# A change to a kernel

A Trainium2 kernel in raw Bass for eight cores. Each change is traced through the code before it is run; then its result is given, and at the end why.

## The inputs

From the reference program:

~~~python
kernel_name = 'mk_seq_postln_d1_jaxref_2048_489fbf'
def setup_inputs(seed: int = 0):
    np.random.seed(seed)
    _w = jnp.asarray
    def _L0_attn_setup():
        import jax, jax.numpy as jnp
        import numpy as np
        B, S, H = (4, 2048, 2048)
        key = jax.random.key(seed)
        k1, k2, k3 = jax.random.split(key, 3)
        xav_qkv = float(np.sqrt(6.0 / (H + 3 * H)))
        xav_out = float(np.sqrt(6.0 / (H + H)))
        return {'hidden_states': jax.random.normal(k1, (B, S, H), dtype=jnp.float32), 'w_qkv': jax.random.uniform(k2, (3 * H, H), minval=-xav_qkv, maxval=xav_qkv, dtype=jnp.float32), 'b_qkv': jnp.zeros((3 * H,), dtype=jnp.float32), 'w_out': jax.random.uniform(k3, (H, H), minval=-xav_out, maxval=xav_out, dtype=jnp.float32), 'b_out': jnp.zeros((H,), dtype=jnp.float32)}
    _L0_attn_in = _L0_attn_setup()
    def _L0_ffn_setup():
        import jax, jax.numpy as jnp
        import numpy as np
        B, S, D, H = (8, 4096, 2048, 5120)
        def ternarize_weight(w):
            abs_mean = jnp.maximum(jnp.mean(jnp.abs(w)), 1e-05)
            thr = 0.7 * abs_mean
            one = jnp.ones((), dtype=w.dtype)
            q = jnp.where(w > thr, one, jnp.where(w < -thr, -one, jnp.zeros((), dtype=w.dtype)))
            return w + jax.lax.stop_gradient(q * abs_mean - w)
        key = jax.random.key(seed)
        k1, k2, k3 = jax.random.split(key, 3)
        x = jax.random.normal(k1, (B, S, D), dtype=jnp.float32)
        w_fc = jax.random.normal(k2, (H, D), dtype=jnp.float32) / np.sqrt(D).astype(np.float32)
        w_proj = jax.random.normal(k3, (D, H), dtype=jnp.float32) / np.sqrt(H).astype(np.float32)
        return {'x': x, 'w_fc': w_fc, 'w_proj': w_proj}
    _L0_ffn_in = _L0_ffn_setup()
    _d = {
        "L0_attn_hidden_states": _L0_attn_in["hidden_states"],
        "L0_attn_w_qkv": _L0_attn_in["w_qkv"],
        "L0_attn_b_qkv": _L0_attn_in["b_qkv"],
        "L0_attn_w_out": _L0_attn_in["w_out"],
        "L0_attn_b_out": _L0_attn_in["b_out"],
        "L0_ffn_w_fc": _L0_ffn_in["w_fc"],
        "L0_ffn_w_proj": _L0_ffn_in["w_proj"],
    }
    _x0 = _d["L0_attn_hidden_states"]
    _d["L0_attn_hidden_states"] = jax.random.normal(jax.random.fold_in(jax.random.key(seed), 1), (8, 2048, 2048), dtype=_x0.dtype)
    del _x0
    return _d
~~~

## The kernel

This version passes the check below. Parts that the changes do not touch are left out, as marked.

~~~python
import contextlib
import numpy as np
import concourse.bass as bass
import concourse.mybir as mybir
from concourse.bass_utils import run_bass_kernel_spmd
F32 = mybir.dt.float32
BF16 = mybir.dt.bfloat16
FP16 = mybir.dt.float16
FP8 = mybir.dt.float8e4
AL = mybir.AluOpType
AF = mybir.ActivationFunctionType
AX = mybir.AxisListType
KB = 1024
ENGINES = ("sync", "gpsimd", "scalar", "vector", "tensor")
ENGSEM = {"vector": "sV", "scalar": "sA", "gpsimd": "sG", "tensor": "sP"}
ORDER = (1, 6, 7, 5, 2, 3, 4)
BANK = {1: 0, 2: 0, 6: 1, 5: 1, 3: 1, 7: 2, 4: 2}
OPENS = (1, 6, 7)
SLICED = (1, 2, 4, 5, 7, 6, 3)
# ... lines 20 to 24 left out
class Prog:
    def __init__(self, nc):
        self.nc = nc
        self.queue = {e: [] for e in ENGINES}
        self.total = {}
    def op(self, eng, fn, waits=(), mark=True):
        tok = None
        waits = list(waits)
        if mark:
            sem = ENGSEM[eng]
            n = self.total.get(sem, 0)
            if eng != "tensor" and n > 1:
                waits.append((sem, n - 1))
            self.total[sem] = n + 1
            tok = (sem, n + 1)
        self.queue[eng].append((fn, [t for t in waits if t is not None],
                                (tok[0], 1) if mark else None))
        return tok
    def dma(self, eng, out, in_, sem, waits=()):
        self.total[sem] = self.total.get(sem, 0) + 16
        self.queue[eng].append((lambda e: e.dma_start(out=out, in_=in_),
                                [t for t in waits if t is not None], (sem, 16)))
        return (sem, self.total[sem])
    def finalize(self):
        nc = self.nc
        handles = {}
        with contextlib.ExitStack() as stack:
            for name in self.total:
# ... lines 53 to 71 left out
def build_core():
# ... lines 73 to 93 left out
    y1s = scratch("y1s", [2, 7, 128, 8192])
# ... lines 95 to 102 left out
    def region(name, off, size):
        assert off + size <= AREA, (name, off)
        ap = nc.alloc_sbuf_tensor_at(name, [128, size // 2], BF16, offset=base + off).ap()
        regions.append((off, size, ap))
    def at(off, n, dt, of=None):
        size = 4 if dt == F32 else 1 if dt == FP8 else 2
        for r_off, r_size, ap in regions:
            if of is not None and of != r_off:
                continue
            if r_off <= off and off + n * size <= r_off + r_size:
                part = ap[:, (off - r_off) // 2:(off - r_off + n * size) // 2]
                return part if dt == BF16 else part.bitcast(dt)
        raise AssertionError((off, n))
# ... lines 116 to 132 left out
    RM0 = 192 * KB
# ... lines 134 to 138 left out
    for k in range(2):
        region("cp%d" % k, SRCP0 + 8 * KB * k, 8 * KB)
    region("sums", SUM0, 8 * KB)
    region("stg", STG0, 16 * KB)
    region("rm", RM0, 12 * KB)
    pb = [nc.alloc_psum_tensor("pb%d" % i, [128, 512], F32).ap() for i in range(8)]
    P = Prog(nc)
    P.op("gpsimd", lambda e: e.memset(idn, 0.0))
    t_idn = P.op("gpsimd", lambda e: e.affine_select(
        out=idn, in_=idn, compare_op=AL.not_equal, fill=1.0, base=0,
        pattern=[[-1, 128]], channel_multiplier=1), waits=[("sG", P.total["sG"])])
# ... lines 150 to 161 left out
    def stage_store(i, n, outs_ins, waits, held=()):
        toks = None
        for out, in_ in outs_ins:
            toks = P.dma("gpsimd", out, in_, "dG%d" % i, waits=waits)
        for k in range(i, i + n):
            stage_free[k] = [toks] + list(held)
        return toks
    def all_stages():
        return [t for free in stage_free for t in free]
    def engines_now():
        return [(x, P.total[x]) for x in ("sV", "sA", "sG")]
    ready = {}
    done = set()
    def stored(key, tok):
        have = ready.setdefault(key, {})
        have[tok[0]] = max(have.get(tok[0], 0), tok[1])
    def when(key):
        assert key in done, key
        return list(ready[key].items())
    sums = [at(SUM0 + 2 * KB * i, 512, F32) for i in range(4)]
    sum_half = [at(SUM0 + KB * i, 256, F32) for i in range(4)]
    def stage_place(kind, width, hi_dt, key, store_aps, parts=2):
        def place(p):
            i, free = stage_take()
            raw = STG0 + 2 * KB * i
            if kind == "A":
                vh = at(raw, 1024, hi_dt).rearrange("p (a h c) -> p a h c", a=parts, h=2)[:, :, 0, :]
                vl = at(raw, 1024, BF16).rearrange("p (a h c) -> p a h c", a=parts, h=2)[:, :, 1, :]
            else:
                vh = at(raw, 2 * width, hi_dt)[:, 0:width]
                vl = at(raw, 2 * width, BF16)[:, width:2 * width]
            def commit(t):
                stored(key, stage_store(i, 1, store_aps(p, at(raw, 2 * width, BF16)), [t]))
            return vh, vl, free, commit
        return place
    def pieces(src, toks, kind, place, buf, split=False):
        (s11, s12, s21, s22), (t11, t12, t21, t22) = src, toks
# ... lines 199 to 250 left out
    def run_all(gen):
        try:
            while True:
                next(gen)
        except StopIteration as e:
            return e.value
    def to_b(dst, kt):
        def aps(p, sl):
            return [(dst[p - 1, :, kt * 1024:(kt + 1) * 1024], sl)]
        return aps
    def to_a_tokens(dst, kt):
        def aps(p, sl):
            return [(dst[:, p - 1, :, kt * 512:(kt + 1) * 512].rearrange("q p c -> p q c"),
                     sl.rearrange("p (q c) -> p q c", q=2))]
        return aps
    def to_a_rows(dst, kt):
        def aps(p, sl):
            return [(dst[:, p - 1, :, kt * 256:(kt + 1) * 256].rearrange("j p c -> p j c"),
                     sl.rearrange("p (j c) -> p j c", j=4))]
        return aps
    srcp = [at(SRCP0 + 8 * KB * i, 2048, F32) for i in range(2)] + [at(RM0 + 4 * KB, 2048, F32)]
    srcp_free = [[], []]
    srcp_pos = [0]
    class Task:
# ... lines 275 to 279 left out
        def load(self):
# ... lines 281 to 289 left out
        def start(self):
            self.load()
# ... lines 292 to 296 left out
    def task_step():
        t = tasks[0]
        if t.gen is None:
            t.start()
            if len(tasks) > 1 and tasks[1].loaded is None and (
                    tasks[1].src_wait is None or tasks[1].src_wait in done):
                if srcp_free[srcp_pos[0]] is not None:
                    tasks[1].load()
# ... lines 305 to 319 left out
    def ensure(key):
        while key not in done:
            assert tasks, key
            task_step()
    def prep_body(kind, key, store_aps):
        def body(i, tok):
            t = yield from pieces(blocks_of(i), [tok] * 4, kind,
                                  stage_place(kind, 512, BF16, key, store_aps), sums)
            return [t, (ENGSEM["scalar"], P.total["sA"])]
        return body
    def prep_task(kind, src, key, store_aps, last, eng="gpsimd"):
        return Task([key] if last else [], src, prep_body(kind, key, store_aps), load_eng=eng)
    def x_tasks():
        return [prep_task("B", xt_in[1, kt], ("x", 1), to_b(xs, kt), kt == 7) for kt in range(8)]
    def wo_tasks(ob):
        return [prep_task("B", wo_in[ob, kt], ("wo", ob), to_b(wos[ob], kt), kt == 7)
                for kt in range(8)]
    def abs_task(src, c, key):
# ... lines 338 to 343 left out
        return Task([key] if key else [], src, body)
    abs_tok = [None]
    misc_free = [[], []]
    thr_tok = [None, None]
    def tern_stats(w):
# ... lines 349 to 351 left out
        def part2():
            t1 = P.op("tensor", lambda e: e.matmul(
                pb[7][:, 0:1], ones, col(CABS + w), start=True, stop=True),
                waits=[t, t_const] + misc_free[1])
            t2 = P.op("vector", lambda e: e.tensor_scalar(
                col(CMEAN + w), pb[7][:, 0:1], INV_N, EPS, op0=AL.mult, op1=AL.max), waits=[t1])
            misc_free[1] = [t2]
            P.op("vector", lambda e: e.tensor_single_scalar(
                col(CTHR + w), col(CMEAN + w), 0.7, op=AL.mult), waits=[t2])
            t3 = P.op("vector", lambda e: e.tensor_single_scalar(
                col(CNTHR + w), col(CMEAN + w), -0.7, op=AL.mult), waits=[t2])
            thr_tok[w] = t3
            if w == 1:
                t4 = P.op("vector", lambda e: e.tensor_tensor(
                    col(CS), col(CMEAN), col(CMEAN), op=AL.mult), waits=[t2])
                t5 = P.op("vector", lambda e: e.tensor_tensor(
                    col(CS), col(CS), col(CMEAN + 1), op=AL.mult), waits=[t4])
                thr_tok[1] = t5
        later(2, part2)
    def tern_task(w, src, key, kind, dst_q, last):
        def body(i, tok):
            a, fa = stage_take()
            q = at(STG0 + 2 * KB * a, 2048, FP8)
# ... lines 375 to 379 left out
            s = at(STG0 + 2 * KB * b, 2048, FP8)
# ... lines 381 to 394 left out
            stored(key, stage_store(a, 1, [(dst_q[0], q.rearrange("p (r c) -> p r c", r=4))], [t2], [t5]))
            stored(key, stage_store(b, 1, [(dst_q[1], s.rearrange("p (r c) -> p r c", r=4))], [t5]))
            yield 6.0
            return [t2]
        return Task([key] if last else [], src, body)
    def tern_fc(quad, kg):
        d = fcs[quad][:, :, kg * 512:(kg + 1) * 512]
        return tern_task(0, wfc_in[quad, kg], ("fc", quad), "A",
                         (d[0:4].rearrange("r p c -> p r c"), d[4:8].rearrange("r p c -> p r c")),
                         kg == 3)
    def tern_pr(db, kt):
        d = prs[db][:, :, kt * 512:(kt + 1) * 512]
        return tern_task(1, wpr_in[db, kt], ("pr", db), "B",
# ... lines 408 to 411 left out
    def later(n, fn):
        deferred.append((unit_no[0] + n, fn))
# ... lines 414 to 419 left out
    rm = [at(RM0, 1024, F32), at(RM0 + 4 * KB, 1024, F32)]
    racc = at(RM0 + 8 * KB, 1024, F32)
# ... lines 422 to 426 left out
    def softmax_task(qb, kt):
        def body(i, tok):
# ... lines 429 to 438 left out
            else:
                g = P.op("gpsimd", lambda e: e.tensor_tensor(
                    racc, racc, e0[:, 0:1024], op=AL.add), waits=[t, ("sG", P.total["sG"])])
# ... lines 442 to 445 left out
            t2 = yield from pieces((c[0], c[2], c[1], c[3]), [t] * 4, "A", stage_place(
                "A", 512, FP16, ("e", qb), to_a_tokens(es[qb], kt)), sums)
            if kt == 7:
                later(3, lambda: row_sums(qb, g))
            return [t2, g, (ENGSEM["scalar"], P.total["sA"])]
        return Task([("e", qb)] if kt == 7 else [], ss[qb, kt], body, src_wait=("s", qb))
    def row_sums(qb, g):
        t = None
        for c in range(8):
            t = P.op("tensor", lambda e, c=c: e.matmul(
                pb[6][:, c:c + 1], racc[:, 128 * c:128 * (c + 1)], ones[:, 0:1],
                start=True, stop=True), waits=([g] + misc_free[0]) if c == 0 else (),
                mark=(c == 7))
        racc_free[0] = [t]
        t2 = P.op("vector", lambda e: e.reciprocal(col(RINV + 8 * qb, 8), pb[6][:, 0:8]), waits=[t])
        misc_free[0] = [t2]
        rinv_tok[qb] = t2
        done.add(("rinv", qb))
    def max_part1(qb):
        t = None
        for c in range(8):
            b = 6 + c // 4
            t = P.op("tensor", lambda e, c=c, b=b: e.transpose(
                pb[b][:, 128 * (c % 4):128 * (c % 4 + 1)], rm[qb][:, 128 * c:128 * (c + 1)], idn),
                waits=[rm_tok[qb], t_idn] + misc_free[b - 6], mark=(c % 4 == 3))
            if c % 4 == 3:
                m = P.op("vector", lambda e, b=b, c=c: e.tensor_reduce(
                    col(MCOL + 4 * (b - 6), 4), pb[b].rearrange("p (c k) -> p c k", c=4),
                    axis=AX.X, op=AL.max), waits=[t])
                misc_free[b - 6] = [m]
        for c in range(8):
            m = P.op("vector", lambda e, c=c: e.tensor_single_scalar(
                racc[:, 128 * c:128 * (c + 1)], idn, col(MCOL + c), op=AL.mult),
                waits=[m, t_idn] + racc_free[0] if c == 0 else ())
        later(2, lambda: max_part2(qb, m, t))
    def max_part2(qb, m, tp):
        toks = []
        for b in (6, 7):
            t = P.op("tensor", lambda e, b=b: e.matmul(
                pb[b], ones, racc[:, 512 * (b - 6):512 * (b - 5)], start=True, stop=True),
                waits=[m, t_const] + misc_free[b - 6])
            t2 = P.op("scalar", lambda e, b=b: e.copy(
                rm[qb][:, 512 * (b - 6):512 * (b - 5)], pb[b]), waits=[t, tp])
            misc_free[b - 6] = [t2]
            toks.append(t2)
        racc_free[0] = [t]
        mb_tok[qb] = toks
        n = sum(1 for x in tasks if x.loaded is not None)
        tasks[n:n] = [softmax_task(qb, kt) for kt in range(8)]
    bslots16 = {p: B0 + 16 * KB * i for i, p in enumerate(ORDER)}
    srce = [[at(SRCE0 + 8 * KB * g + 2 * KB * i, 512, F32) for i in range(4)] for g in range(2)]
    srce_all = [at(SRCE0 + 8 * KB * g, 2048, F32) for g in range(2)]
    srce_free = [[], []]
    bank_ok = {}
    state = [dict(), dict()]
    def cadd(p, g, tok, c, bias):
        s = state[g]
        x, y, w = pb[3 * g], pb[3 * g + 1], pb[3 * g + 2]
# ... lines 504 to 510 left out
        if p == 1:
            s["t1"] = P.op("scalar", lambda e: e.copy(c[1], x), waits=[tok] + srce_free[g])
            bank_ok[(g, 0)] = [s["t1"]]
        elif p == 6:
            s["u2"] = add3(c[2], y, b1, c[1], [tok, s["t1"]] + srce_free[g])
            bank_ok[(g, 1)] = [s["u2"]]
        elif p == 7:
            s["p7"] = tok
        elif p == 5:
            t = add3(c[3], y, b1, c[1], [tok])
            bank_ok[(g, 1)] = [t]
            s["c22"] = P.op("vector", lambda e: e.tensor_tensor(c[3], w, c[3], op=AL.add),
                            waits=[t, s["p7"]])
            bank_ok[(g, 2)] = [s["c22"]]
        elif p == 3:
            s["c12"] = add3(c[1], y, b0, c[1], [tok])
            bank_ok[(g, 1)] = [s["c12"]]
        elif p == 4:
            s["c21"] = P.op("vector", lambda e: e.tensor_tensor(c[2], w, c[2], op=AL.add),
                            waits=[tok])
            bank_ok[(g, 2)] = [s["c21"]]
    def c11_copy(g, tok, c, bias):
        s = state[g]
        if bias:
            s["c11"] = P.op("scalar", lambda e: e.activation(
                c[0], pb[3 * g], AF.Identity, bias=bias[0]), waits=[tok, t_bqkv])
        else:
            s["c11"] = P.op("scalar", lambda e: e.copy(c[0], pb[3 * g]), waits=[tok])
        bank_ok[(g, 0)] = [s["c11"]]
    def to_operand(kind, key, place, bias_of=None):
        def run(p, g, tok):
# ... lines 542 to 544 left out
            if p == 2:
                c11_copy(g, tok, c, bias)
            if p == 4:
                s = state[g]
                toks = [s["c11"], s["c12"], s["c21"], s["c22"]]
                o = (0, 1, 2, 3) if kind == "B" else (0, 2, 1, 3)
                t = run_all(pieces([c[i] for i in o], [toks[i] for i in o], kind,
                                   stage_place(kind, 512, BF16, key, place(g)), sums))
                srce_free[g] = [t, (ENGSEM["scalar"], P.total["sA"])]
        return run
    def to_scores(qb, kt_of, first):
        def run(p, g, tok):
            c = srce[g]
            cadd(p, g, tok, c, None)
            if p == 2:
                c11_copy(g, tok, c, None)
            if p == 4:
                s = state[g]
                a = srce_all[g]
                toks = [s["c11"], s["c12"], s["c21"], s["c22"]]
                t = P.dma("gpsimd", ss[qb, kt_of(g)], a, "dS%d" % g, waits=toks)
                stored(("s", qb), t)
                if first and g == 0:
                    m = P.op("vector", lambda e: e.tensor_tensor(
                        rm[qb], a[:, 0:1024], a[:, 1024:2048], op=AL.max), waits=toks + rm_guard)
                else:
                    m = P.op("vector", lambda e: e.tensor_tensor(
                        rm[qb], rm[qb], a[:, 0:1024], op=AL.max), waits=toks + [rm_tok[qb]])
# ... lines 573 to 577 left out
    yt = [[at(SRCP0 + 4 * KB * (2 * g + i), 1024, F32) for i in range(2)] for g in range(2)]
    yt_free = [[[], []], [[], []]]
    bout_t = at(SUM0 + 4 * KB, 1024, F32)
# ... lines 581 to 585 left out
    def row_scale(rt, rs, nmr):
# ... lines 587 to 591 left out
        t = P.op("vector", lambda e: e.scalar_tensor_tensor(
            col(nmr + rt), col(MV), -1.0, col(rs + rt), op0=AL.mult, op1=AL.mult), waits=[t])
# ... lines 594 to 599 left out
    def to_rows(tile_of, scale_of, c_waits, finish):
        def run(p, g, tok):
# ... lines 602 to 604 left out
            def fold(i, j, ap, t):
                y = tile_of(g, i, j)
                return P.op("vector", lambda e: e.scalar_tensor_tensor(
                    y, ap, scale_of(g, i), y, op0=AL.mult, op1=AL.add), waits=[t] + c_waits(g, i))
            if p == 2:
                t = fold(0, 0, pb[3 * g], tok)
                bank_ok[(g, 0)] = [t]
# ... lines 612 to 621 left out
    def out_step(qb, qh, ob):
        loaded = {}
        got = {}
        def begin():
            if qh == 0 and qb == 0:
                bout_tok[0] = P.dma("gpsimd", bout_t, bout_in[:, ob * 1024:(ob + 1) * 1024], "dD",
                                    waits=bout_free[0])
            for g in range(2):
                for i in range(2):
                    r0 = rows_of(qb, i, 2 * qh + g)
# ... lines 632 to 634 left out
        def begin2():
            for g in range(2):
                for i in range(2):
                    loaded[(g, i)] = P.op("vector", lambda e, g=g, i=i: e.tensor_tensor(
                        yt[g][i], yt[g][i], bout_t, op=AL.add),
                        waits=[loaded[(g, i)], bout_tok[0]])
            bout_free[0] = [loaded[(1, 1)]]
        def finish(g, i, j, t):
            jt = 2 * qh + g
            rt = qb * 8 + i * 4 + jt
            stats(rt, 2 * ob + j, yt[g][i][:, 512 * j:512 * (j + 1)], t)
            got[(g, i)] = got.get((g, i), 0) + 1
            if got[(g, i)] == 2:
                r0 = rows_of(qb, i, jt)
                t = P.dma("gpsimd", yraw[r0:r0 + 128, ob * 1024:(ob + 1) * 1024], yt[g][i],
                          "dW%d%d" % (g, i), waits=[t])
                yt_free[g][i] = [t, bn_tok[rt]]
                stored(("y", qb, qh), t)
                if ob == 1:
                    ln1_tok[rt] = row_scale(rt, RS1, NMR1)
                    if (g, i) == (1, 1):
                        done.add(("y", qb, qh))
                        later(2, lambda: add_y1t(qb, qh))
        run = to_rows(lambda g, i, j: yt[g][i][:, 512 * j:512 * (j + 1)], lambda g, i: col(RINV + qb * 8 + i * 4 + 2 * qh + g),
# ... lines 659 to 674 stand in the diff
        v = yin[i].rearrange("p (r i c) -> p r i c", r=4, i=2)
        for r in range(4):
            r0 = rows_of(sb, r // 2, 2 * qh + r % 2)
            src = yraw[r0:r0 + 128, :].rearrange("p (i c) -> p i c", i=2)[
                :, :, 128 * kt:128 * kt + 128]
            y["tok"] = P.dma("sync", v[:, r], src, "dI%d" % i,
                             waits=(yin_free[i] + when(("y", sb, qh))) if r == 0 else ())
    def y1t_norm(y):
        t = yin[y["slot"]]
        for r in range(4):
            rt = y["sb"] * 8 + (r // 2) * 4 + 2 * y["qh"] + r % 2
            y["ok"] = P.op("scalar", lambda e, r=r, rt=rt: e.activation(
                t[:, 256 * r:256 * (r + 1)], t[:, 256 * r:256 * (r + 1)], AF.Identity,
                bias=col(NMR1 + rt), scale=col(RS1 + rt)), waits=[y["tok"], ln1_tok[rt]])
    def y1t_turn(y):
        sb, qh, kt = y["sb"], y["qh"], y["kt"]
        key = ("y1", sb)
        v = yin[y["slot"]].rearrange("p (r i c) -> p r i c", r=4, i=2)
        pt = None
        for i in range(2):
            for r in range(4):
# ... lines 696 to 727 stand in the diff
                task_step()
    def to_hidden(sb, quad):
        def run(p, g, tok):
            c = srce[g]
# ... lines 732 to 742 stand in the diff
                act(1, "c12")
            elif p == 4:
                act(2, "c21")
                t = run_all(pieces([c[0], c[2], c[1], c[3]],
                                   [s["c11"], s["c21"], s["c12"], s["c22"]], "A", stage_place(
                                       "A", 512, BF16, ("h", sb),
                                       to_a_rows(hs[sb], 2 * quad + g), 4), sums))
                srce_free[g] = [t, (ENGSEM["scalar"], P.total["sA"])]
        return run
    SRCE2 = 162 * KB
    zt_off = [178 * KB + 2 * KB * k for k in range(7)] + [140 * KB]
    zt_free = [[[] for _ in range(4)] for _ in range(2)]
    a2_off = (192 * KB, 152 * KB, 120 * KB)
    B2_AT = [10 * KB * k for k in range(12)] + [142 * KB, 130 * KB]
    def ffn2_step(sb, jt):
        loaded = {}
        got = [0, 0]
        def begin():
            for i in range(2):
                r0 = rows_of(sb, i, jt)
                for k in range(4):
                    loaded[(i, k)] = P.dma("gpsimd", zt[i][k], yraw[r0:r0 + 128, 512 * k:512 * (k + 1)],
                                           "dZ%d%d" % (i, k), waits=zt_free[i][k])
        def begin2():
# ... lines 767 to 800 left out
    srce2 = [[at(SRCE2 + 8 * KB * g + 2 * KB * k, 512, F32) for k in range(4)] for g in range(2)]
    zt = [[at(zt_off[4 * i + k], 512, F32) for k in range(4)] for i in range(2)]
    b2 = {(p, d): at(B2_AT[2 * i + d], 10240, FP8) for i, p in enumerate(ORDER) for d in range(2)}
    a2 = [at(a2_off[k], 5120, BF16) for k in range(3)]
    regions[:] = main_regions
    steps = []
    def full_a(slot, g, kt, hl, dt=BF16):
        return at(slot, 4096, dt)[:, kt * 512 + hl * 256 + g * 128:kt * 512 + hl * 256 + g * 128 + 128]
    def full_b(slot, kt, hl, dt=BF16):
        return at(slot, 8192, dt)[:, kt * 1024 + hl * 512:kt * 1024 + hl * 512 + 512]
    def step(kind, akey, asrc, bkey, bsrc, run, begin=None, begin2=None, budget=0.0, y1t=0,
             ahi=BF16, bhi=BF16, after=None):
        steps.append(dict(kind=kind, akey=akey, asrc=asrc, bkey=bkey, bsrc=bsrc, run=run,
                          begin=begin, begin2=begin2, budget=budget, y1t=y1t, ahi=ahi, bhi=bhi, after=after))
    def bias_cols(quad):
        return lambda g: (bqkv[:, 4 * quad + g:4 * quad + g + 1],
                          bqkv[:, 4 * quad + 2 + g:4 * quad + 2 + g + 1])
    for qb in range(2):
        for sb in range(2):
            for qh in range(2):
                last = (sb, qh) == (1, 1)
                def after(qb=qb):
                    done.add(("s", qb))
                    later(3, lambda: max_part1(qb))
                step("full", ("k", sb), lambda p, sb=sb, qh=qh: ks[sb, qh, p - 1], ("q", qb),
                     lambda p, qb=qb: qs[qb, p - 1],
                     to_scores(qb, lambda g, sb=sb, qh=qh: sb * 4 + qh * 2 + g, (sb, qh) == (0, 0)),
                     budget=6.0, after=after if last else None)
    for ob in range(2):
        for sb in range(2):
            for qh in range(2):
                last = (sb, qh) == (1, 1)
                step("full", ("v", sb), lambda p, sb=sb, qh=qh: vs[sb, qh, p - 1], ("wo", ob),
                     lambda p, ob=ob: wos[ob, p - 1],
                     to_operand("B", ("u", ob),
                                lambda g, ob=ob, sb=sb, qh=qh: to_b(us[ob], sb * 4 + qh * 2 + g)),
                     budget=6.0, after=(lambda ob=ob: done.add(("u", ob))) if last else None)
    for ob in range(2):
        for qb in range(2):
            for qh in range(2):
                begin, begin2, run = out_step(qb, qh, ob)
                step("full", ("e", qb), lambda p, qb=qb, qh=qh: es[qb, qh, p - 1], ("u", ob),
                     lambda p, ob=ob: us[ob, p - 1], run, begin=begin, begin2=begin2,
                     budget=0.0, y1t=1.4 if ob else 0, ahi=FP16)
# ... lines 845 to 851 stand in the diff
        for jt in range(4):
            begin, begin2, run = ffn2_step(sb, jt)
            step("pr", ("h", sb), lambda p, sb=sb, jt=jt: hs[sb, jt, p - 1], ("pr", 1),
                 lambda p: None, run, begin=begin, begin2=begin2)
    n_abs = [(wfc_in[q, k], 4 * q + k) for q in range(10) for k in range(4)] + \
        [(wpr_in[d, k], 40 + 20 * d + k) for d in range(2) for k in range(20)]
    def abs_group(w):
        return [abs_task(src, c, ("abs", w) if c == 40 * w + 39 else None)
                for src, c in n_abs[40 * w:40 * w + 40]]
    def stats_task(w):
        def body(i, tok):
            tern_stats(w)
            yield 0.5
            return []
        return Task([], None, body)
    background = [(t, 7.6) for t in x_tasks()]
    background += [(t, 1.5) for t in abs_group(0)] + [(stats_task(0), 0.0)]
    background += [(t, 7.6) for t in wo_tasks(0)]
    background += [(t, 1.5) for t in abs_group(1)] + [(stats_task(1), 0.0)]
    background += [(t, 7.6) for t in wo_tasks(1)]
    background += [(tern_fc(q, k), 6.0) for q in range(10) for k in range(4)]
    groups = [(sb, quad, g) for sb in range(2) for quad in range(12) for g in range(2)]
    cell_at = [[A0 + 2 * KB * i for i in range(7)],
               [A0 + 14 * KB + 2 * KB * i for i in range(5)] + [RM0, RM0 + 2 * KB]]
    acell = [{p: at(cell_at[j][i], 1024, BF16) for i, p in enumerate(SLICED)} for j in range(2)]
# ... lines 877 to 881 left out
    def weight_gen(n, i, tok):
# ... lines 883 to 888 left out
        return pieces(src, [tok] * 4, "A", place, sum_tiles("A", src, sums[0]), split=True)
    def tokens_gen(kt, i, tok, buf, free):
        def place(p):
            slot = bslots16[p]
            def commit(t):
                bpiece[(p, kt)] = t
            return full_b(slot, kt, 0), full_b(slot, kt, 1), free, commit
        src = blocks_of(i)
        return pieces(src, [tok] * 4, "B", place, buf)
# ... lines 898 to 900 left out
    for n in range(4 * len(groups) // 2):
        spare = min(spare + (4.5 if n % 2 else 3.0), 12.0)
        mine = []
        while background and spare > 0 and n > 2:
            t, cost = background.pop(0)
            spare -= cost
            mine.append(t)
        per_unit.append(mine)
        order += [("t", t) for t in mine if t.src is not None]
        if n + 2 < 2 * len(groups):
            order.append(("w", n + 2))
    loaded_raw = []
    def raw_ahead(k):
        while len(loaded_raw) < min(k, len(order)):
            kind, x = order[len(loaded_raw)]
            src = xt_in[0, x] if kind == "x" else x.src if kind == "t" else None
            if kind == "w":
                sb, quad, g = groups[x // 2]
                src = wqkv_in[quad, g, x % 2]
            i = len(loaded_raw) % 3
            loaded_raw.append((i, P.dma("sync", srcp[i], src, "dR%d" % i, waits=raw_free[i])))
# ... lines 922 to 927 left out
    def raw_done(i, toks):
        raw_free[i] = toks
        raw_ahead(next_raw[0] + 2)
    def last_ops():
        return [("sV", P.total["sV"]), ("sA", P.total["sA"])]
    set_free = [[], []]
    raw_ahead(3)
    for kind, x in order[:10]:
        i, tok = raw_next()
        if kind == "x":
            run_all(tokens_gen(x, i, tok, srce[x % 2], set_free[x % 2]))
            set_free[x % 2] = last_ops()
        else:
            run_all(weight_gen(x, i, tok))
# ... lines 942 to 944 left out
    def load_half(src, key, p, half, tok):
        t = P.dma("sync", at(bslots16[p] + 8 * KB * half, 4096, BF16),
                  src[:, 4096 * half:4096 * (half + 1)], "d%s%d" % ("BH"[half], p),
                  waits=[tok] + when(key))
# ... lines 949 to 951 left out
    def run_pending():
        while pending:
            c, toks, kind, key, aps, end = pending.pop(0)
            o = (0, 1, 2, 3) if kind == "B" else (0, 2, 1, 3)
            src = [c[0][i] for i in o]
            t = run_all(pieces(src, [toks[i] for i in o], kind, stage_place(kind, 512, BF16, key, aps),
                               sum_tiles(kind, src, sums[1])))
            srce_free[c[1]] = [t, ("sA", P.total["sA"])]
            if end:
                done.add(key)
    for n in range(2 * len(groups)):
        unit_no[0] = n - 2 * len(groups)
        run_deferred()
        sb, quad, g = groups[n // 2]
        half = n % 2
        for p in SLICED:
            ops = []
            slot = bslots16[p]
            for k in range(4):
# ... lines 971 to 974 left out
                if k == 0:
                    w.append(cell_ok[(n, p)])
                    if half == 0:
                        w += bank_of_free.get(p, [])
                ops += [(ah, full_b(slot, kt, 0), w), (ah, full_b(slot, kt, 1), ()),
                        (al, full_b(slot, kt, 0), ())]
            for k, (lhs, rhs, w) in enumerate(ops):
                t = P.op("tensor", lambda e, lhs=lhs, rhs=rhs, p=p, go=(half == 0 and k == 0),
                         end=(half == 1 and k == 11): e.matmul(
                             pb[p - 1], lhs, rhs, start=go, stop=end, skip_group_check=True),
                         waits=w, mark=(k == 11))
            used[(n, p)] = t
        if sb == 0 and quad == 11 and g == 1:
# ... lines 988 to 993 left out
        for t in per_unit[n]:
            i, tok = raw_next() if t.src is not None else (None, None)
            free = run_all(t.body(i, tok))
# ... lines 997 to 1004 left out
        if half == 0:
            if gen:
                run_all(gen)
# ... lines 1008 to 1013 left out
        b0 = bqkv[:, 4 * quad + g:4 * quad + g + 1]
        b1 = bqkv[:, 4 * quad + 2 + g:4 * quad + 3 + g]
        def add(out, p, b, x, waits):
            if b is None:
                return P.op("vector", lambda e: e.tensor_tensor(out, pb[p - 1], x, op=AL.add),
                            waits=[u[p]] + waits)
            return P.op("vector", lambda e: e.scalar_tensor_tensor(
                out, pb[p - 1], b, x, op0=AL.add, op1=AL.add), waits=[u[p], t_bqkv] + waits)
        t1 = P.op("scalar", lambda e, c=c: e.copy(c[1], pb[0]), waits=[u[1]] + free)
# ... lines 1023 to 1025 left out
        c11 = add(c[0], 2, b0, c[1], [t1] + free)
        bank_of_free[2] = [c11]
# ... lines 1028 to 1039 left out
        if gen:
            run_all(gen)
# ... lines 1042 to 1044 left out
        kq = quad % 4
        if quad < 4:
            kind, key, aps = "B", ("q", sb), to_b(qs[sb], 2 * kq + g)
        elif quad < 8:
            kind, key, aps = "A", ("k", sb), to_a_tokens(ks[sb], 2 * kq + g)
        else:
            kind, key, aps = "A", ("v", sb), to_a_tokens(vs[sb], 2 * kq + g)
        pending.append(((c, cs), (c11, c12, c21, c22), kind, key, aps, kq == 3 and g == 1))
    run_pending()
    pe_end = ("sP", P.total["sP"])
    for g in range(2):
        for b in range(3):
            bank_ok[(g, b)] = bank_of_free[3 * g + b + 1]
    misc_free[0] = list(bank_of_free[7])
    srcp_free[:] = raw_free[:2]
    rm_guard[:] = raw_free[2] + [pe_end]
    racc_free[0] = raw_free[2] + [pe_end]
    tasks.extend(t for t, _ in background)
    late = []
    late_credit = [0.0]
    def late_loads():
        for t in late[:2]:
            i = srcp_pos[0]
            if t.loaded is None and srcp_free[i] is not None:
                srcp_pos[0] ^= 1
                t.loaded = (i, P.dma("sync", srcp[i], t.src, "dT%d" % i, waits=srcp_free[i]),
                            unit_no[0])
                srcp_free[i] = None
    def late_step():
        late_loads()
        t = late.pop(0)
        i, tok, _ = t.loaded
# ... lines 1077 to 1083 stand in the diff
        while late and us > 0 and late_credit[0] > 0 and unit_no[0] - late[0].loaded[2] >= 3:
            late_credit[0] -= 6.0
            late_step()
    units = [(i, n) for i in range(len(steps)) for n in range(7)]
    cell_free = [[used[(2 * len(groups) - 2, SLICED[-1])]] for _ in range(3)]
    cell_free += [[pe_end] for _ in range(3)]
    chunks = []
    ring = ring2 = 0
    for u, (i, n) in enumerate(units):
        s = steps[i]
        p = ORDER[n]
        if s["kind"] == "full":
            ring = (ring + ring % 2) % 6
            chunks.append((u, 0, [ring, ring + 1], A0 + 4 * KB * ring, 4096, 0, 3))
            ring = (ring + 2) % 6
        elif s["kind"] == "fc":
            chunks.append((u, 0, [ring], A0 + 4 * KB * ring, 2048, 0, 6))
            ring = (ring + 1) % 6
        else:
            k = 6 + ring2 % 3
            ring2 += 1
            chunks.append((u, 0, [k], k - 6, 5120, 0, 3))
    cell_free += [[] for _ in range(3)]
    cell_busy = [False] * 8 + [True]
    chunk_of = {}
    for x in chunks:
        chunk_of.setdefault(x[0], []).append(x)
    next_chunk = [0]
    chunk_tok = {}
    def load_chunks(u):
        while next_chunk[0] < len(chunks):
            cu, c, cells, off, n, part, look = chunks[next_chunk[0]]
            if cu > u + look or any(cell_busy[k] for k in cells):
# ... lines 1117 to 1123 left out
            src = s["asrc"](ORDER[m])
            waits = [t for k in cells for t in cell_free[k]] + when(s["akey"])
            chunk_tok[(cu, c)] = P.dma(
                "sync", a2[off] if s["kind"] == "pr" else at(off, n, FP8 if s["kind"] == "fc" else BF16),
# ... lines 1128 to 1132 left out
    b_free = {p: [used[(2 * len(groups) - 1, p)]] for p in ORDER}
    def load_b(i, p):
        s = steps[i]
        ensure_any(s["bkey"])
        b_tok[p] = [P.dma("sync", at(bslots16[p], 8192, BF16), s["bsrc"](p), "dB%d" % p,
                          waits=b_free.get(p, []) + when(s["bkey"]))]
    def load_b2(k, waits):
        p, d = ORDER[k // 2], k % 2
        b_tok[(p, d)] = [P.dma("sync", b2[(p, d)], prs[d, TERN_B[p]], "dP%d" % k,
                               waits=waits + when(("pr", d)))]
    def product(u):
        i, n = units[u]
        s = steps[i]
        p = ORDER[n]
        opens = p in OPENS
        toks = [None, None]
        parts = chunk_of[u]
        for x in parts:
            _, c, cells, off, width, part, _ = x
            for g in range(2):
# ... lines 1153 to 1160 left out
                elif s["kind"] == "fc":
                    bo = bslots16[p]
                    for kt in range(8):
                        a = at(off, 2048, FP8)[:, kt * 256 + g * 128:kt * 256 + g * 128 + 128]
                        ops += [(a, full_b(bo, kt, 0, s["bhi"])), (a, full_b(bo, kt, 1))]
                else:
                    for kt in range(20):
                        b = b2[(p, g)][:, kt * 512:(kt + 1) * 512]
                        for hl in range(2):
                            o = kt * 256 + hl * 128
                            ops.append((a2[off][:, o:o + 128], b))
                for k, (lhs, rhs) in enumerate(ops):
# ... lines 1173 to 1175 left out
                    if k == 0:
                        waits = [chunk_tok[(u, c)]]
                        if c == 0:
                            waits += b_tok[(p, g) if s["kind"] == "pr" else p]
                            waits += bank_ok.get((g, BANK[p]), [])
                    t = P.op("tensor", lambda e, lhs=lhs, rhs=rhs, bank=bank,
                             go=(first and opens), end=(end and x is parts[-1]): e.matmul(
                                 pb[bank], lhs, rhs, start=go, stop=end, skip_group_check=True),
                             waits=waits, mark=end)
                    if end:
                        toks[g] = t
            for k in cells:
                cell_free[k] = [toks[1]]
                cell_busy[k] = False
        return p, toks
    y1t_due = [0.0]
    load_chunks(0)
    for p in ORDER:
        first = bpiece[(p, 0)]
        load_half(qs[0, p - 1], ("q", 0), p, 1, used[(2 * len(groups) - 1, p)])
        b_tok[p] = [first, bpiece[(p, 7)]]
    for u in range(len(units)):
        i, n = units[u]
        s = steps[i]
        unit_no[0] = u
        run_deferred()
        if s["kind"] == "pr" and n == 0 and steps[i - 1]["kind"] == "fc":
            for g in range(2):
                srce[g] = srce2[g]
        if n == 0 and s["kind"] == "fc" and steps[i - 1]["kind"] == "full":
            for g in range(2):
                srcp_free[g] = yt_free[g][0] + yt_free[g][1]
            late.extend([tern_pr(d, k) for d in range(2) for k in range(20)])
# ... lines 1209 to 1215 stand in the diff
            assert not tasks
            now = engines_now()
# ... lines 1218 to 1231 stand in the diff
            elif n < 6:
                for k in range(14):
                    if (10 * k + 9) // 16 == n:
                        load_b2(k, [toks[1]])
        if p == 4:
            finish_begun()
        for g in range(2):
            s["run"](p, g, toks[g])
        if n == 6 and s["after"]:
            s["after"]()
        if n == 0 and s["begin"]:
            s["begin"]()
        if n == 2 and s["begin2"]:
            s["begin2"]()
        if nxt is not None and nxt["kind"] == "pr" and s["kind"] == "fc" and n == 6:
            tail = [toks[1]] + engines_now() + all_stages() + cell_free[7]
            for k in range(14):
                if (10 * k + 9) // 16 >= 6:
                    load_b2(k, tail if k >= 12 else [toks[1]])
            cell_free[8] = [toks[1]]
            cell_busy[8] = False
            for k in range(4):
                zt_free[0][k] = tail
                zt_free[1][k] = tail
            for g in range(2):
# ... lines 1257 to 1263 stand in the diff
            y1t_due[0] += s["y1t"]
            if y1t_due[0] >= 1:
                y1t_due[0] -= 1
                pump_y1t(1)
        if u + 1 < len(units):
            load_chunks(u + 1)
    finals = [("dO%d%d" % (i, k), P.total["dO%d%d" % (i, k)]) for i in range(2) for k in range(4)]
    P.op("sync", lambda e: e.nop(), waits=finals, mark=False)
    P.finalize()
    return nc
_NC_CACHE = []
def kernel(L0_attn_hidden_states, L0_attn_w_qkv, L0_attn_b_qkv, L0_attn_w_out,
           L0_attn_b_out, L0_ffn_w_fc, L0_ffn_w_proj):
    x = np.asarray(L0_attn_hidden_states, dtype=np.float32)
    wqkv = np.asarray(L0_attn_w_qkv, dtype=np.float32)
    bqkv = np.asarray(L0_attn_b_qkv, dtype=np.float32)
    wout = np.asarray(L0_attn_w_out, dtype=np.float32)
    bout = np.asarray(L0_attn_b_out, dtype=np.float32)
    wfc = np.asarray(L0_ffn_w_fc, dtype=np.float32)
    wproj = np.asarray(L0_ffn_w_proj, dtype=np.float32)
    def rows_left(w, quads):
        v = w.reshape(quads, 2, 256, 2, 4, 2, 128).transpose(0, 4, 6, 1, 3, 5, 2)
        return np.ascontiguousarray(v).reshape(quads, 4, 128, 2048)
    def rows_right(w, quads):
# ... lines 1288 to 1292 left out
    shared = dict(
# ... lines 1294 to 1300 left out
    if not _NC_CACHE:
        _NC_CACHE.append(build_core())
    nc = _NC_CACHE[0]
    in_maps = [dict(shared, x=np.ascontiguousarray(x[i]), xt=tokens(x[i])) for i in range(8)]
    res = run_bass_kernel_spmd(nc, in_maps, core_ids=list(range(8)))
    return np.stack([np.asarray(res.results[i]["out"]) for i in range(8)], axis=0)
~~~

## The check

Each version is built for the chip and then run in the instruction-level simulator with its race detector on. The run must end, and the outputs must be finite and agree with the reference within bounds. A version can fail by a data race, a semaphore race, a deadlock, NaN or inf, wrong values, a read of memory that it has not written, or a refusal by the build. The simulator fills memory that was never written with NaN and refuses most reads of bytes that still belong to an earlier tile.

## Change 1, to the kernel above

~~~diff
--- before.py
+++ after.py
@@ -659,16 +659,14 @@
                       lambda g, i: [loaded[(g, i)], rinv_tok[qb]], finish)
         return begin, begin2, run
     bout_free = [[]]
-    yin = [at(RM0 + 4 * KB * i, 1024, F32) for i in range(2)]
-    ycp = [at(RM0 + 8 * KB + 2 * KB * i, 512, F32) for i in range(2)]
-    yin_free = [[], []]
-    ycp_free = [[]]
+    yin = [at(RM0 + 4 * KB * i, 1024, F32) for i in range(3)]
+    yin_free = [[], [], []]
     y1t_queue = []
     y1t_no = [0]
-    y1t_at = {"load": None, "norm": None}
+    y1t_line = [None, None, None]
     def add_y1t(sb, qh):
         for kt in range(8):
-            y1t_queue.append(dict(sb=sb, qh=qh, kt=kt, slot=y1t_no[0] % 2))
+            y1t_queue.append(dict(sb=sb, qh=qh, kt=kt, slot=y1t_no[0] % 3))
             y1t_no[0] += 1
     def y1t_load(y):
         sb, qh, kt, i = y["sb"], y["qh"], y["kt"], y["slot"]
@@ -696,32 +694,31 @@
                 pt = P.op("tensor", lambda e, i=i, r=r: e.transpose(
                     pb[6 + i][:, 128 * r:128 * (r + 1)], v[:, r, i, :], idn),
                     waits=([y["ok"], t_idn] + misc_free[i]) if r == 0 else (), mark=(r == 3))
-            cp = P.op("scalar", lambda e, i=i: e.copy(ycp[i], pb[6 + i]),
-                      waits=[pt] + ycp_free[0])
-            misc_free[i] = [cp]
         yin_free[y["slot"]] = [pt]
-        c = [ycp[0][:, 0:256], ycp[0][:, 256:512], ycp[1][:, 0:256], ycp[1][:, 256:512]]
+        c = [pb[6][:, 0:256], pb[6][:, 256:512], pb[7][:, 0:256], pb[7][:, 256:512]]
         def aps(p, sl):
             d = y1s[sb, p - 1, :, kt * 1024:(kt + 1) * 1024].rearrange("p (h c) -> p h c", h=2)
             return [(d[:, :, 256 * qh:256 * qh + 256], sl.rearrange("p (h c) -> p h c", h=2))]
-        x = run_all(pieces(c, [cp] * 4, "B", stage_place("B", 256, FP16, key, aps), sum_half))
-        ycp_free[0] = [x, (ENGSEM["scalar"], P.total["sA"])]
+        x = run_all(pieces(c, [pt] * 4, "B", stage_place("B", 256, FP16, key, aps), sum_half))
+        for i in range(2):
+            misc_free[i] = [x, (ENGSEM["scalar"], P.total["sA"])]
         if qh == 1 and kt == 7:
             done.add(key)
     def pump_y1t(n):
         for _ in range(n):
-            if y1t_at["norm"]:
-                y1t_turn(y1t_at["norm"])
-            y1t_at["norm"] = None
+            if y1t_line[2]:
+                y1t_turn(y1t_line[2])
             nxt = y1t_queue.pop(0) if y1t_queue else None
             if nxt:
                 y1t_load(nxt)
-            if y1t_at["load"]:
-                y1t_norm(y1t_at["load"])
-            y1t_at["norm"], y1t_at["load"] = y1t_at["load"], nxt
+            if y1t_line[1]:
+                y1t_norm(y1t_line[1])
+            y1t_line[:] = [nxt, y1t_line[0], y1t_line[1]]
+    def y1t_left():
+        return bool(y1t_queue) or any(y1t_line)
     def ensure_any(key):
         while key not in done:
-            if y1t_queue or y1t_at["load"] or y1t_at["norm"]:
+            if y1t_left():
                 pump_y1t(1)
             else:
                 assert tasks, key
@@ -732,11 +729,12 @@
             s = state[g]
             cadd(p, g, tok, c, None)
             def act(i, name):
-                s[name] = P.op("vector", lambda e: e.scalar_tensor_tensor(
-                    c[i], c[i], 0.0, c[i], op0=AL.max, op1=AL.mult), waits=[s[name]])
+                t = P.op("scalar", lambda e: e.activation(c[i], c[i], AF.Relu), waits=[s[name]])
+                s[name] = P.op("scalar", lambda e: e.activation(c[i], c[i], AF.Square), waits=[t])
             if p == 2:
-                c11_copy(g, tok, c, None)
-                act(0, "c11")
+                t = P.op("scalar", lambda e: e.activation(c[0], pb[3 * g], AF.Relu), waits=[tok])
+                bank_ok[(g, 0)] = [t]
+                s["c11"] = P.op("scalar", lambda e: e.activation(c[0], c[0], AF.Square), waits=[t])
             elif p == 5:
                 act(3, "c22")
             elif p == 3:
@@ -845,7 +843,7 @@
     for sb in range(2):
         for quad in range(10):
             step("fc", ("fc", quad), lambda p, quad=quad: fcs[quad, TERN_A[p]], ("y1", sb),
-                 lambda p, sb=sb: y1s[sb, p - 1], to_hidden(sb, quad), budget=2.4, y1t=0.5 if sb == 0 else 0,
+                 lambda p, sb=sb: y1s[sb, p - 1], to_hidden(sb, quad), budget=2.6, y1t=0.5 if sb == 0 else 0,
                  bhi=FP16,
                  after=(lambda sb=sb: done.add(("h", sb))) if quad == 9 else None)
     for sb in range(2):
@@ -1077,7 +1075,6 @@
         srcp_free[i] = run_all(t.body(i, tok))
         for k in t.keys:
             done.add(k)
-        late_loads()
     def late_pump(us):
         late_loads()
         late_credit[0] = min(late_credit[0] + us, 12.0)
@@ -1209,7 +1206,7 @@
         if n == 0 and s["kind"] == "fc" and steps[i + 1]["kind"] == "pr":
             while late:
                 late_step()
-            cell_free[6] = yin_free[0] + yin_free[1] + ycp_free[0]
+            cell_free[6] = yin_free[0] + yin_free[1] + yin_free[2]
             cell_free[7] = srcp_free[0] + srcp_free[1]
         load_chunks(u)
         if n == 0 and s["akey"][0] == "e" and steps[i - 1]["akey"][0] == "v":
@@ -1218,14 +1215,13 @@
             bout_free[0] = now
             for g in range(2):
                 yt_free[g] = [now, now]
-            yin_free[:] = [now, now]
-            ycp_free[0] = now
+            yin_free[:] = [now, now, now]
         p, toks = product(u)
         b_free[p] = [toks[1]]
         nxt = steps[i + 1] if i + 1 < len(steps) else None
         if nxt is not None and nxt["bkey"] != s["bkey"]:
             if nxt["kind"] == "fc" and s["kind"] == "full":
-                for q in ORDER[:4] if n == 3 else ORDER[n:n + 1] if n > 3 else ():
+                for q in ORDER[:6] if n == 5 else ORDER[n:n + 1] if n > 5 else ():
                     load_b(i + 1, q)
             elif nxt["kind"] != "pr":
                 load_b(i + 1, p)
@@ -1257,7 +1253,7 @@
                 srce_free[g] = tail
         if s["kind"] == "fc":
             changing = s["bkey"] != steps[i + 1]["bkey"] or (s["bkey"] != steps[i - 1]["bkey"] and n < 4)
-            late_pump(0.0 if changing else s["budget"])
+            late_pump(0.0 if changing or y1t_left() else s["budget"])
         elif s["kind"] == "full":
             pump(s["budget"])
         if s["kind"] != "pr":
~~~

### Trace

1. The hunks, in order.
- `yin` grows from two to three 4 KB slots, at RM0, RM0+4 KB and RM0+8 KB. `ycp` and `ycp_free` go, the line of waiting entries has three places, and slots are taken `% 3`.
- In `y1t_turn` the scalar copy of pb[6] and pb[7] to SBUF goes. `pieces` now takes four [128, 256] PSUM slices, and `misc_free` is set after `pieces`.
- `pump_y1t` becomes a three-stage line, and `y1t_left` is new.
- `to_hidden` squares the relu on ScalarE in two instructions. c11 reads pb[3g] with Relu.
- The fc budget goes from 2.4 to 2.6.
- `late_loads()` goes from the end of `late_step`.
- `cell_free[6]` names three yin lists, and the reset sets three.
- B loads for the first fc step start at n == 5 instead of n == 3.
- `late_pump` gets 0 while y1t work is left.

2. Space. `region("rm", RM0, 12 * KB)` holds 12 KB. Slot 2 ends at RM0 + 8 + 4 = 12 KB, so `at` finds all three. Slot 2 covers racc, as ycp did.
Does the DMA into slot 2 overtake the TensorE read of racc in `row_sums(1)`? The load waits `when(("y", sb, qh))`. Those tokens are dWgi counts from ob 1, above the ob 0 stores for qb 1 on the same semaphores. These waited on folds with `rinv_tok[qb]`, the reciprocal that waits for the racc matmuls. The chain closes.

3. The line, by hand.
- Pump 0 loads y0 into slot 0, giving the line [y0, -, -].
- Pump 1 loads y1 (slot 1): [y1, y0, -].
- Pump 2 loads y2 (slot 2), norms line[1] = y0, and shifts to [y2, y1, y0].
- Pump 3 turns y0, which sets `yin_free[0] = [pt]`, then loads y3 into slot 0 behind that token, and norms y1.

A middle trip k turns k-3, loads k in the same slot and norms k-2. At the end `nxt` is None and three more pumps empty the line. `any(y1t_line)` keeps `ensure_any` pumping until the last turn adds the key. pt is the i = 1 transpose, the last of eight; matmuls complete in program order, so it covers all reads of the slot.

4. Banks 6 and 7 as free lists. The next transposes wait on `misc_free[i] = [x, sA total]`, with x the token from `pieces`. `last_ops()` returns only sV and sA, and the start-up code uses it to free `pieces` sources. That indicates the source readers are on VectorE and ScalarE, so reuse of the banks looks covered.

5. What does `pieces` do with the four slices? Its lines 199 to 250 are left out. What the printed code shows is its contract: four blocks, seven pieces in `ORDER = (1, 6, 7, 5, 2, 3, 4)`, and a scratch `sum_half` of four 256-wide F32 tiles. The recombination in `cadd` is Strassen's form, so some B pieces must be sums or differences of two blocks.
Before the change the blocks were `ycp[...]` in SBUF. Now all four are `pb[6]` and `pb[7]`. A sum of any two blocks has both tensor inputs in PSUM. The Trainium skill's PSUM page states that a VectorE instruction may take at most one tensor input from PSUM; given two, the chip reads the second as zeros with no error. GpSimd cannot touch PSUM at all, and ScalarE's bias is a per-partition column, not a 256-wide tensor. No engine has a single legal two-input instruction for that sum.
Could `pieces` copy a block to SBUF first? The scratch comes from the same argument as before, the call has no new flag, and the diff does not touch `pieces`. Nothing printed shows such a copy.

6. The same slices under the bank rule. `pieces` uses ScalarE too, as `(ENGSEM["scalar"], P.total["sA"])` follows each call. If ScalarE converts s11 from pb[6] while VectorE forms a sum from pb[6], two engines read one bank in all quadrants. The skill's PSUM page says that raises PSUM_COLLISION, reads against reads included. Both only wait on pt, as far as the call shows (`[pt] * 4`). The inner waits are unseen, so this stays possible and second in rank.

7. Printed adds for comparison. `add` uses `pb[p - 1]` with x = c[...] in SBUF, `cadd` uses w with c[3], and `max_part2` copies from one bank. Every visible two-input add has one PSUM operand. The y1t sums would be the first with two.

8. `to_hidden`. For p == 2, Relu of pb[3g] into c[0] waits on tok and frees bank (g, 0) by t, the sole reader in that step. Square waits on t and works in place. `act` waits on `s[name]`, then on its own t. Is c[0] still read by the last `pieces`? p == 1 ran earlier on ScalarE with `srce_free[g]`, and that queue is FIFO, so the write of c[0] follows. Values match: relu(x)² equals max(x, 0)·x. Later readers take the Square token.

9. `late_step` without the trailing `late_loads`. On entry it loads `late[:2]`: late[0] holds one srcp slot and late[1] the other. After the pop the new late[0] is already loaded, so `late[0].loaded[2]` is not an index into None. The next `late_step` or `late_pump` loads the one after. In the drain `while late`, each trip loads first. With the last element `late[:2]` has one entry. Closed.

10. B loads. At n == 5, `ORDER[:6]` are the six already multiplied, each with `b_free` set; at n == 6 the seventh follows. `ensure_any(("y1", 0))` may pump there. Each slot is loaded once before fc unit 0. Closed.

11. Reset and tail. `yin_free[:] = [now, now, now]` gives three lists. a2[0] at 192 KB covers 10 KB of the three slots, and `cell_free[6]` names all three pt tokens. ycp has no other use.

12. Ranking. The scheduling changes hold. The deciding place is `c = [pb[6]..., pb[7]...]` given to `pieces`: pairwise sums with two PSUM inputs, certain on every schedule if `pieces` is unchanged Strassen code. An operand rule of this kind should be met when the instruction is built. If it is not, the next candidates are a bank conflict between ScalarE and VectorE and then wrong values from zeros. `pieces` being unseen leaves some room for a pass. The forecast is a refusal by the build.

Verdict before the run: the build refuses it (chance of passing: 22 in 100).

### Result

The version was refused by the build.

~~~text
AssertionError: tensor_tensor: in0 and in1 cannot both be in PSUM; an instruction reads at most one non-scalar input from PSUM (copy one to SBUF first)
  line 1268, in build_core: P.finalize()
  line 70, in finalize: block.vector(make("vector"))
  line 63, in run: ins = fn(eng)
  line 201, in <lambda>: return P.op("vector", lambda e: e.tensor_tensor(out, a, b, op=op), waits=waits)
~~~

## Trying a fix

Step 5 found this: the refused `tensor_tensor` takes `a` and `b` from the `pb[6]`/`pb[7]` slices in `c`. A repair must put all four blocks in SBUF. Slots fill RM0's 12 KB, but the transposed 4 KB slot can hold both 512-column F32 copies once its eight transposes finish.

~~~diff
--- before.py
+++ after.py
@@ -695,12 +695,15 @@
                     pb[6 + i][:, 128 * r:128 * (r + 1)], v[:, r, i, :], idn),
                     waits=([y["ok"], t_idn] + misc_free[i]) if r == 0 else (), mark=(r == 3))
-        yin_free[y["slot"]] = [pt]
-        c = [pb[6][:, 0:256], pb[6][:, 256:512], pb[7][:, 0:256], pb[7][:, 256:512]]
+        flat = yin[y["slot"]]
+        for i in range(2):
+            cp = P.op("scalar", lambda e, i=i: e.copy(
+                flat[:, 512 * i:512 * (i + 1)], pb[6 + i]), waits=[pt])
+            misc_free[i] = [cp]
+        c = [flat[:, 256 * k:256 * (k + 1)] for k in range(4)]
         def aps(p, sl):
             d = y1s[sb, p - 1, :, kt * 1024:(kt + 1) * 1024].rearrange("p (h c) -> p h c", h=2)
             return [(d[:, :, 256 * qh:256 * qh + 256], sl.rearrange("p (h c) -> p h c", h=2))]
-        x = run_all(pieces(c, [pt] * 4, "B", stage_place("B", 256, FP16, key, aps), sum_half))
-        for i in range(2):
-            misc_free[i] = [x, (ENGSEM["scalar"], P.total["sA"])]
+        x = run_all(pieces(c, [cp] * 4, "B", stage_place("B", 256, FP16, key, aps), sum_half))
+        yin_free[y["slot"]] = [x, (ENGSEM["scalar"], P.total["sA"])]
         if qh == 1 and kt == 7:
             done.add(key)
~~~

All four blocks become SBUF slices. Both copies wait for the last transpose, so neither overwrites a column still to be read, and each bank is freed by its copy. The next load of the slot, and `cell_free[6]`, wait for `x` and the ScalarE count, as `ycp` reuse did. No space is added. The new risk is a longer slot lifetime, but the turn needs only earlier loads, so no cycle appears. ScalarE Relu and Square remain unproved by a run. Chance of passing: 86 in 100.

The patched version passed the check.

The run confirms that the patched version passes the check; it was not run on a chip. The patch cures the fault: the blocks given to `pieces` lie in SBUF. It gives up the direct PSUM read and the slot's release at `pt`, so a slot's next load waits for `pieces` too. The other hunks passed only together. That the refused `tensor_tensor` came from the `pieces` call in `y1t_turn` was inferred, since the lines of `pieces` are left out; the pass bears it out. The sentence "A repair must put all four blocks in SBUF" is stricter than the rule: it is enough that no VectorE instruction has two tensor inputs in PSUM, so copying only some of the blocks could also meet it, depending on which pairs `pieces` combines.

## Why change 1 failed

The rule is that one VectorE instruction reads at most one non-scalar input from PSUM. It stands in the message and on the Trainium skill's PSUM page. Before the change, the ScalarE copies into `ycp` protected these lines: whichever two blocks the sum helper took, both were in SBUF. The refusal comes inside `P.finalize()` because the queued lambdas are only called there.

On a chip. The build refuses this version, so no program exists and nothing reaches a chip.

The trace in hindsight. Step 5 decided it: four PSUM blocks into an unchanged `pieces` that must combine pairs. It rested on left-out lines and on the product pattern; the message's `tensor_tensor(out, a, b, op=op)` confirms the two-input form. Step 7 says "Every visible two-input add has one PSUM operand", which is false: the `racc` add and the `bout_t` add in `begin2` have none; at most one is right. Step 10's "`ORDER[:6]` are the six already multiplied" holds, since `b_free[p]` is set before the loads. The bank conflict of step 6 was never reached by a run; in the patched version ScalarE's copy is the only printed reader of `pb[6]` and `pb[7]` in `y1t_turn`, so it is gone there. Step 4's inference about the readers inside `pieces` stays unshown: its statement that the start-up code uses `last_ops()` to free the sources is not supported by the printed lines, where the result goes to `set_free`, which is passed with the scratch `srce[x % 2]`.

To carry over. When a change removes a PSUM-to-SBUF copy and passes the bank slices to a shared helper, check every two-tensor instruction of that helper for both inputs now in PSUM.
